# A change to a kernel

A Trainium2 kernel in raw Bass. Each change is traced through the code before it is run; then its result is given, and at the end why.

## The inputs

The reference program's inputs, by name, type and shape:

~~~text
x: float32 [3125, 128]
src: int32 [103125]
dst: int32 [103125]
edge_type_5: int32 [103125]
node_type_5: int32 [3125]
L0_gnn_Wq: float32 [128, 128]
L0_gnn_Wk: float32 [128, 128]
L0_gnn_Wv: float32 [128, 128]
L0_gnn_ln1_g: float32 [128]
L0_gnn_ln1_b: float32 [128]
L0_gnn_ln2_g: float32 [128]
L0_gnn_ln2_b: float32 [128]
L0_gnn_W1: float32 [128, 512]
L0_gnn_b1: float32 [512]
L0_gnn_prelu_w: float32 [512]
L0_gnn_W2: float32 [512, 128]
L0_gnn_b2: float32 [128]
L2_gnn_W_typed: float32 [5, 128, 128]
L2_gnn_al_w: float32 [5, 32, 32]
L2_gnn_ar_w: float32 [5, 32, 32]
L2_gnn_W_res: float32 [128, 128]
L2_gnn_b_res: float32 [128]
L3_gnn_W: float32 [128, 128]
L3_gnn_b: float32 [128]
L3_gnn_lin_W: float32 [128, 128]
L3_gnn_lin_b: float32 [128]
~~~

## The kernel

This version passes the check below. Parts that the changes do not touch are left out, as marked.

~~~python
from contextlib import ExitStack
import concourse.bass as bass
from concourse import mybir
ALU = mybir.AluOpType
ACT = mybir.ActivationFunctionType
AX = mybir.AxisListType
F32 = mybir.dt.float32
BF16 = mybir.dt.bfloat16
I32 = mybir.dt.int32
BIG = 1e30
NEG_SLOPE = 0.2
ROUND = 12582912.0
EPS = 1e-5
class Signals(dict):
    def __init__(self, owner, sem):
        super().__init__()
        self.owner, self.sem = owner, sem
    def __missing__(self, name):
        self[name] = self.sem(f"{self.owner}_{name}")
        return self[name]
def gnn_kernel(nc, a, out):
    N, D = a["x"].shape
    E = a["src"].shape[0]
    LANES = 128
    NT = -(-N // LANES)
    LAST = N - (NT - 1) * LANES
    PAD = NT * LANES
    SLOTS = 6
    RUN = 8
    STEPS = -(-((E + N * (SLOTS - 1)) // SLOTS) // LANES)
    STEPS += STEPS % 2
    HALF = STEPS // 2
    ROWS = LANES * STEPS
    H0 = 8
    H2 = 4
    NTYPE = a["L2_gnn_W_typed"].shape[0]
    FF = a["L0_gnn_W1"].shape[1]
    FC = FF // 128
# ... lines 39 to 44 stand in the diff
    assert EP * EC == E and NB * BATCH == EC
    LO = 64
    RB = -(-(RUN + E + RUN) // RUN)
    RBW = RB * RUN
    FS = 13
# ... lines 50 to 52 left out
    HXW = D + 2 * H2
# ... lines 54 to 57 left out
    EL = ESTEPS * J
    EDGES = LANES * EL
    assert EDGES - EL < E
    with ExitStack() as ctx:
        def sb(name, shape, dt=F32):
            return ctx.enter_context(nc.sbuf_tensor(name, shape, dt))
        def sem(name):
# ... lines 65 to 71 stand in the diff
        kv_d = dram("kv_d", [PAD, 2 * D])
        y_d = [dram(f"y{k}_d", [PAD, D]) for k in range(2)]
        h_d = dram("h_d", [PAD, D + H2])
        hr_d = dram("hr_d", [PAD, H2])
        hre_d = dram("hre_d", [EDGES + PAD, H2])
# ... lines 77 to 82 left out
        X = sb("X", [128, NT, D])
        R = sb("R", [128, NT, D])
# ... lines 85 to 135 left out
        ident = sb("ident", [128, 128])
        before = sb("before", [128, 128])
        ones = sb("ones", [128, 128])
        zeros = sb("zeros", [128, 4 * STEPS])
# ... lines 140 to 144 left out
        line_f = sb("line_f", [128, NT])
        line_i = sb("line_i", [128, NT], I32)
        counts = sb("counts", [128, NT])
# ... lines 148 to 155 stand in the diff
        node_along = R[:, :, :].rearrange("p t d -> p (t d)").bitcast(I32)
        past_first = T1_ends[:, 0:PAD // 2].bitcast(BF16)
        info = sb("info", [128, NT, 4])
        row0_i = sb("row0_i", [128, NT], I32)
# ... lines 160 to 176 left out
        pos_i = sb("pos_i", [128, STEPS], I32)
        low_i = sb("low_i", [128, STEPS], I32)
        high_i = sb("high_i", [128, STEPS], I32)
        low_f = sb("low_f", [128, STEPS])
        high_f = sb("high_f", [128, STEPS])
# ... lines 182 to 188 stand in the diff
        penaltyT_edge = sb("penaltyT_edge", [H0, 128])
        contT_edge = sb("contT_edge", [128, 128])
        cont2_edge = sb("cont2_edge", [128, 1])
        cont_edge = sb("cont_edge", [128, 1])
        fetch_row = [sb(f"fetch_row{b}", [128, FS], I32) for b in range(2)]
        fetched = [sb(f"fetched{b}", [128, FS * RUN], I32) for b in range(2)]
        fetched_f = sb("fetched_f", [128, FS, SLOTS])
# ... lines 196 to 207 stand in the diff
        b1 = sb("b1", [128, FC])
        pw = sb("pw", [128, FC])
        rows_in = {n: sb("row_" + n, [128, D]) for n in
                   ("L0_gnn_ln1_g", "L0_gnn_ln1_b", "L0_gnn_ln2_g", "L0_gnn_ln2_b", "L0_gnn_b2",
                    "L2_gnn_b_res", "L3_gnn_lin_b")}
        Wt_in = sb("Wt_in", [128, NTYPE, D])
# ... lines 214 to 225 stand in the diff
        linT = sb("linT", [128, D])
        eps_c = sb("eps_c", [128, 1])
# ... lines 228 to 242 left out
        Gs = sb("Gs", [128, D + H0])
        EsT = sb("EsT", [128, 256])
        GsT = sb("GsT", [128, 256])
        CT = sb("CT", [128, 256])
        CTx = sb("CTx", [128, 256])
# ... lines 248 to 259 stand in the diff
        shifted_ready, zeros_ready, rowinfo_zeroed = sem("shifted_ready"), sem("zeros_ready"), sem("rowinfo_zeroed")
# ... lines 261 to 266 stand in the diff
        onehots_ready = [sem("onehots_ready0"), sem("onehots_ready1")]
        onehots_used = [sem("onehots_used0"), sem("onehots_used1")]
        rowinfo_scattered, rowinfo_loaded = sem("rowinfo_scattered"), sem("rowinfo_loaded")
        fetch_staged = [sem("fetch_staged0"), sem("fetch_staged1")]
        fetch_landed = [sem("fetch_landed0"), sem("fetch_landed1")]
        fetch_used = [sem("fetch_used0"), sem("fetch_used1")]
        fetch_chain = sem("fetch_chain")
        line_landed = [sem(f"line_landed{k}") for k in range(BUFS)]
        line_counted = sem("line_counted")
        node_tables = sem("node_tables")
        stored_out = sem("stored_out")
        carries_landed = sem("carries_landed")
        LS = {n: Signals(n, sem) for n in ("att0", "sum1", "att2", "sum3")}
        TS = {n: Signals(n, sem) for n in ("proj", "ffn", "typed", "gcn")}
# ... lines 281 to 290 left out
        def event(name):
            family, _, turn = name.partition(" ")
            order = turns.get(family[2:])
            order = attentions if family == "V:EG" else order
            if name[2:] in prepared.get(name[:2], ()):
                family, turn, order = name[:2] + "prepared", name[2:], prepared[name[:2]]
            elif name[-1] in numbered.get(name[2:-1], ""):
                family, turn, order = name[:-1].replace(" ", "_"), name[-1], numbered[name[2:-1]]
            elif order is None or turn not in order:
                family, turn, order = name.replace(" ", "_"), "", ("",)
            if family not in events:
                events[family] = sem("done_" + family.replace(":", "_"))
            return events[family], order.index(turn) + 1
        block = ctx.enter_context(nc.Block())
        def bc(ap, shape):
            return ap.to_broadcast(shape)
        def view(ap, spec, **kw):
            return ap.rearrange(spec, **kw)
        weight_loads = [(Wqkv[:, n * D:(n + 1) * D], a["L0_gnn_W" + "qkv"[n]]) for n in range(3)]
        weight_loads += [(W1[:, :], a["L0_gnn_W1"]), (W2[:, :, :], view(a["L0_gnn_W2"], "(c p) d -> p c d", p=128)),
# ... lines 311 to 338 stand in the diff
                    sp.dma_start(lanes[0:LANES - 1, at:at + EL], view(ends[0:full], "(p c) -> p c", c=EL)).then_inc(lanes_loaded, 16)
                    sp.dma_start(lanes[LANES - 1:LANES, at:at + E - full], view(ends[full:E], "(o c) -> o c", o=1)).then_inc(lanes_loaded, 16)
# ... lines 341 to 345 left out
            for n, w in width.items():
                nothing = {W0: neutral[0], W2_: neutral[1], D: zeros}[w]
                sp.dma_start(state_d[n][stored_rows[n]:, :], zeros[0:1, 0:w]).then_inc(neutral_written, 16)
                sp.dma_start(view(carry_d[n], "(k p) w -> p k w", p=128),
                             nothing[:, 0:w].unsqueeze(1).to_broadcast([128, NT + 1, w])).then_inc(neutral_written, 16)
            pieces = next(r for r in range(1, EL) if EL % r == 0 and EL * H2 // r <= 4 * STEPS)
# ... lines 352 to 362 stand in the diff
                sp.dma_start(view(final_carry[:, 0:NT * w], "p (t w) -> p t w", w=w),
                             view(carry_d[name][0:PAD, :], "(t p) w -> p t w", p=128)).then_inc(carries_landed, 16)
            def edge_state_stores(name):
# ... lines 366 to 368 left out
                at = w if name == "att2" else 0
                with sp.Fori(0, EHALF) as it:
                    for b in range(2):
                        sp.wait_ge(S[f"ready{b}"], it + 2)
                        sp.dma_start(st[:, bass.ds(it * 2 + b, 1), :], run[b][:, at:at + J * w]).then_inc(S[f"stored{b}"], 16)
                bring_carries(name)
            def state_stores(name):
# ... lines 376 to 378 left out
                with sp.Fori(0, HALF) as it:
                    for b in range(2):
                        sp.wait_ge(S["state_ready"], it * 2 + b + 1)
                        sp.dma_start(st[:, bass.ds(it * 2 + b, 1), :], state[b][:, 0:w]).then_inc(S[f"stored{b}"], 16)
                bring_carries(name)
# ... lines 384 to 390 stand in the diff
            sp.dma_start(edge_i[0:EP, :], view(a["src"], "(p c) -> p c", p=EP)).then_inc(ends_loaded[1], 16)
            sp.wait_ge(*event("V:al0"))
            sp.dma_start(al_in[:, :], view(a["L2_gnn_ar_w"], "t i o -> (t i o)").partition_broadcast(128)).then_inc(al_loaded[1], 16)
# ... lines 394 to 400 stand in the diff
            edge_state_stores("att2")
            whole_table("sum3", 1)
            edge_state_stores("sum3")
            sp.wait_ge(*event("V:x3"))
            sp.dma_start(view(out[0:(NT - 1) * 128, :], "(t p) d -> p t d", p=128), X[:, 0:NT - 1, :]).then_inc(stored_out, 16)
            sp.dma_start(out[(NT - 1) * 128:N, :], X[0:LAST, NT - 1, :]).then_inc(stored_out, 16)
            sp.wait_ge(stored_out, 32)
        @block.gpsimd
        def _(pool):
# ... lines 410 to 419 left out
            nc.gpsimd.iota(part_id_i[:, :], pattern=[[0, 1]], base=0, channel_multiplier=1).then_inc(iotas_ready, 1)
            pool.wait_ge(*event("V:lines"))
            for t in range(NT):
                if t >= BUFS:
                    pool.wait_ge(line_counted, t - BUFS + 1)
                nc.gpsimd.indirect_dma_start(out=lines[t % BUFS], out_offset=None, in_=view(a["dst"], "(p c) -> p c", p=EP),
                                             in_offset=bass.IndirectOffsetOnAxis(ap=line_i[:, t:t + 1], axis=0)).then_inc(line_landed[t % BUFS], 16)
            pool.wait_ge(rowinfo_zeroed, 16)
# ... lines 428 to 431 left out
            with pool.Fori(1, FIT + 1) as use:
                for b in range(2):
                    pool.wait_ge(shifted_ready, 32 * RUN)
                    pool.wait_ge(fetch_staged[b], use)
                    pool.wait_ge(fetch_used[b], use)
# ... lines 437 to 442 stand in the diff
                with pool.Fori(1, HALF + 1) as use:
                    for b in range(2):
                        pool.wait_ge(*table_written)
                        pool.wait_ge(S[f"index{b}"], use)
                        pool.wait_ge(S[f"free{b}"], use)
                        if side is not None:
                            nc.gpsimd.indirect_dma_start(out=dst_row[b][:, 0:side.shape[1]], out_offset=None, in_=side,
                                                         in_offset=bass.IndirectOffsetOnAxis(ap=index_cols[b][:, SLOTS:SLOTS + 1], axis=0)).then_inc(S[f"landed{b}"], 16)
                        for j in range(SLOTS):
                            nc.gpsimd.indirect_dma_start(out=gathered[b][:, j * w:(j + 1) * w], out_offset=None, in_=table,
                                                         in_offset=bass.IndirectOffsetOnAxis(ap=index_cols[b][:, j:j + 1], axis=0)).then_inc(S[f"landed{b}"], 16)
                finish(name, HALF, last_i, carry_to_i)
            def edge_steps(name, table, table_written):
                S = LS[name]
                w = table.shape[1]
                with pool.Fori(1, EHALF + 1) as use:
                    for b in range(2):
                        pool.wait_ge(*table_written)
                        pool.wait_ge(S[f"index{b}"], use)
                        pool.wait_ge(S[f"ready{b}"], use)
                        for j in range(J):
                            nc.gpsimd.indirect_dma_start(out=gathered[b][:, j * w:(j + 1) * w], out_offset=None, in_=table,
                                                         in_offset=bass.IndirectOffsetOnAxis(ap=index_cols[b][:, j:j + 1], axis=0)).then_inc(S[f"landed{b}"], 16)
                finish(name, EHALF, last_edge_i, carry_to_edge_i)
            def finish(name, half, last_i, carry_to_i):
# ... lines 468 to 472 left out
                pool.wait_ge(*event("V:steps " + name))
                for t in range(NT):
                    nc.gpsimd.indirect_dma_start(out=final_state[:, t * w:(t + 1) * w], out_offset=None, in_=state_d[name],
                                                 in_offset=bass.IndirectOffsetOnAxis(ap=last_i[:, t:t + 1], axis=0)).then_inc(S["final_landed"], 16)
# ... lines 477 to 503 stand in the diff
            def steps(name, H, scale):
                S = LS[name]
                per = 16 * (SLOTS + (1 if H else 0))
                for b in range(2):
                    nc.scalar.copy(index_cols[b][:, 0:SLOTS + 1], IX[:, b, :]).then_inc(S[f"index{b}"], 1)
                def pair(it):
                    for b in range(2):
                        act.wait_ge(S[f"landed{b}"], (it + 1) * per)
                        nc.scalar.copy(index_cols[b][:, 0:SLOTS + 1], IX[:, bass.ds(it * 2 + (b + 2), 1), :]).then_inc(S[f"index{b}"], 1)
                        if H:
                            act.wait_ge(S["diffs"], it * 2 + b + 1)
                            nc.scalar.activation(expd[:, 0:(SLOTS + 1) * H], diff[:, 0:(SLOTS + 1) * H], ACT.Exp, scale=scale).then_inc(S["exps"], 1)
                loop(act, HALF, pair)
                exps_of_carries(name, H, scale)
            def edge_steps(name, H):
                S = LS[name]
                for b in range(2):
                    nc.scalar.copy(index_cols[b][:, 0:J], src_lanes[:, b * J:(b + 1) * J]).then_inc(S[f"index{b}"], 1)
                def pair(it):
                    for b in range(2):
                        act.wait_ge(S[f"landed{b}"], (it + 1) * (16 * J))
                        nc.scalar.copy(index_cols[b][:, 0:J], src_lanes[:, bass.ds(it * (2 * J) + (b + 2) * J, J)]).then_inc(S[f"index{b}"], 1)
                        if H:
                            act.wait_ge(S["diffs"], it * 2 + b + 1)
                            nc.scalar.activation(expd[:, 0:2 * J * H], diff[:, 0:2 * J * H], ACT.Exp).then_inc(S["exps"], 1)
                loop(act, EHALF, pair)
                exps_of_carries(name, H, 1.0)
            def exps_of_carries(name, H, scale):
                if H:
                    act.wait_ge(*event("V:md " + name))
                    done(nc.scalar.activation(me[:, 0:2 * H], md[:, 0:2 * H], ACT.Exp, scale=scale), "me " + name)
# ... lines 535 to 550 stand in the diff
                    act.wait_ge(fetch_used[b], it + 1)
                    nc.scalar.copy(fetch_row[b][:, :], table_row[:, bass.ds(it * (2 * FS) + b * FS, FS)]).then_inc(fetch_staged[b], 1)
            loop(act, FIT, fetch)
# ... lines 554 to 556 left out
            act.wait_ge(*event("V:IX"))
            act.wait_ge(lanes_loaded, 16 * 7)
# ... lines 559 to 588 stand in the diff
            def done(ins, name):
                ins.then_inc(event("P:" + name)[0], 1)
# ... lines 591 to 593 left out
            def batch(n):
                for b in range(2):
                    pe.wait_ge(onehots_ready[b], n + 1)
                    for c in range(HA[b]):
                        for u in range(2):
                            mm = nc.tensor.matmul(ps[4][LO * u:LO * (u + 1), 0:NT], oh_lo[b][0:EP, c, :],
                                                  oh_hi[b][0:EP, c, u * NT:(u + 1) * NT], start=False, stop=False)
                    mm.then_inc(onehots_used[b], 1)
            def close_counts():
# ... lines 603 to 630 stand in the diff
            done(nc.tensor.transpose(ps[0][0:4, 0:128], carry4[:, :], ident[:, :]), "lane top")
            pe.wait_ge(*event("V:lane excl"))
            done(nc.tensor.transpose(ps[0][:, 0:4], lane_excl[:, :], ident[0:4, 0:4]), "lane excl")
            pe.wait_ge(*event("V:cont"))
            nc.tensor.transpose(ps[0][0:H0, 0:128], penalty[:, :], ident[:, :])
# ... lines 636 to 649 left out
            def carries(name, H):
                F = D + H
                if H:
                    pe.wait_ge(*event("V:steps " + name))
# ... lines 654 to 663 left out
                else:
                    pe.wait_ge(*event("V:steps " + name))
                    done(nc.tensor.transpose(ps[1][:, 0:128], state[1][:, 0:D], ident[:, :]), "EG " + name)
                pe.wait_ge(*event("V:CTx " + name))
                mm = nc.tensor.transpose(ps[0][:, 0:D], CTx[:, 0:128], ident[:, :])
                if H:
                    mm = nc.tensor.transpose(ps[0][:, D:F], CTx[0:H, 128:256], ident[0:H, 0:H])
# ... lines 671 to 720 stand in the diff
            n_done = [0]
            def done(ins, name=None):
# ... lines 723 to 733 left out
            dve.wait_ge(iotas_ready, 1)
# ... lines 735 to 866 left out
            for t in range(NTYPE):
                v.tensor_copy(view(Wcat[:, t * HXW:t * HXW + D], "p (k h) -> p h k", h=H2), view(Wt_in[:, t, :], "p (h k) -> p h k", h=H2))
                for g in range(2):
                    done(v.tensor_tensor(view(Wprod[:, :], "p (h k) -> p h k", h=H2), view(Wt_in[:, t, :], "p (h k) -> p h k", h=H2),
# ... lines 871 to 876 stand in the diff
            done(last)
            dve.wait_ge(ends_loaded[1], 16)
            v.tensor_scalar(part_i[0:EP, :], edge_i[0:EP, :], LO - 1, None, ALU.bitwise_and)
            done(v.tensor_scalar(edge_i[0:EP, :], edge_i[0:EP, :], LO.bit_length() - 1, None, ALU.arith_shift_right))
# ... lines 881 to 890 left out
            def fetch(it):
                for b in range(2):
# ... lines 893 to 895 left out
                    at = it * (2 * FS) + b * FS
                    v.tensor_scalar(fetched_f[:, :, :], view(fetched[b][:, :], "p (k s) -> p k s", s=RUN)[:, :, 0:SLOTS], -float(N), None, ALU.add).then_inc(fetch_chain, 1)
                    dve.wait_ge(fetch_chain, it * 4 + (2 * b + 1))
                    v.tensor_tensor(fetched_f[:, :, :], fetched_f[:, :, :], VALID[:, bass.ds(at, FS), :], ALU.mult).then_inc(fetch_chain, 1)
                    dve.wait_ge(fetch_chain, it * 4 + (2 * b + 2))
                    v.tensor_scalar(IX[:, bass.ds(at, FS), 0:SLOTS], fetched_f[:, :, :], float(N), None, ALU.add).then_inc(fetch_used[b], 1)
# ... lines 902 to 916 left out
            before_lane, first, last_of, after_lane = (dst_lanes_f[:, c:c + 1] for c in (0, 1, EL, EL + 1))
# ... lines 918 to 936 left out
            def attention_steps(name, H, U):
                S = LS[name]
                F = D + H
# ... lines 940 to 944 left out
                def pair(it):
# ... lines 946 to 950 left out
                    for b in range(2):
# ... lines 952 to 958 left out
                        value = g[:, :, D:]
                        link(v.tensor_tensor(sc, sc, bc(BOUND[:, bass.ds(i, 1), :].rearrange("p o j -> p (o j)").unsqueeze(2), [128, SLOTS, H]), ALU.min))
                        link(v.tensor_reduce(top[:, 0:H], view(sc, "p j h -> p h j"), AX.X, ALU.max))
                        wait(dve, S[f"stored{b}"], it * 16)
                        link(v.scalar_tensor_tensor(new[:, F:F + H], old[:, F:F + H], same_bound[:, bass.ds(i, 1)], top[:, 0:H], ALU.min, ALU.max))
                        v.scalar_tensor_tensor(diff[:, 0:H], old[:, F:F + H], same_bound[:, bass.ds(i, 1)], new[:, F:F + H], ALU.min, ALU.subtract)
                        v.tensor_tensor(view(diff[:, H:(SLOTS + 1) * H], "p (j h) -> p j h", h=H), sc,
                                        bc(new[:, F:F + H].unsqueeze(1), [128, SLOTS, H]), ALU.subtract).then_inc(S["diffs"], 1)
# ... lines 967 to 980 left out
            def edge_attention_steps(name, H, U):
                S = LS[name]
                F = D + H
# ... lines 984 to 1061 left out
            def carries(name, H, U):
                F = D + H
# ... lines 1064 to 1099 left out
            def merge_softmax(name, H, U, target):
                F = D + H
# ... lines 1102 to 1142 left out
            attention_steps("att0", H0, D // H0)
# ... lines 1144 to 1148 left out
            def ffn_hidden(t, second_of):
                dve.wait_ge(S["first"], t + 1)
                p1 = view(ps[1][:, :], "p (c n) -> p c n", c=FC)
                v.tensor_tensor(hb[:, :, :], p1, bc(b1[:, :].unsqueeze(2), [128, FC, 128]), ALU.add).then_inc(S["read"], 1)
                dve.wait_ge(S["read"], t + 1)
                v.scalar_tensor_tensor(hn[:, :, :], hb[:, :, :], 0.0, bc(pw[:, :].unsqueeze(2), [128, FC, 128]), ALU.min, ALU.mult).then_inc(S["chain"], 1)
# ... lines 1155 to 1157 left out
                v.scalar_tensor_tensor(view(hT[:, :], "p (c n) -> p c n", c=FC), hb[:, :, :], 0.0, hn[:, :, :], ALU.max, ALU.add).then_inc(S["hidden"], 1)
                dve.wait_ge(S["hidden"], t + 1)
            def ffn_result(t):
                dve.wait_ge(S["second"], t + 1)
                v.tensor_tensor(R[:, bass.ds(t, 1), :], R[:, bass.ds(t, 1), :], ps[2][:, 0:D].unsqueeze(1), ALU.add).then_inc(S["result"], 1)
# ... lines 1163 to 1167 left out
            dve.wait_ge(S["result"], NT)
# ... lines 1169 to 1172 left out
            def gcn_sum(name, k):
# ... lines 1174 to 1182 left out
                done(v.tensor_tensor(R[:, :, :], fs, over_nodes(dis[k]), ALU.mult), "agg3" if k else "agg1")
            gcn_sum("sum1", 0)
# ... lines 1185 to 1199 stand in the diff
                        ins = v.scalar_tensor_tensor(dest[:, :], bank[:, at:at + HXW], mask, hx[:, :], ALU.mult, ALU.add)
                    if k < NTYPE - 1:
# ... lines 1202 to 1208 stand in the diff
            dve.wait_ge(S["second"], NT)
            done(v.tensor_tensor(R[:, :, :], R[:, :, :], T1[:, :, :], ALU.add))
            done(v.tensor_tensor(R[:, :, :], R[:, :, :], over_tiles(rows_in["L2_gnn_b_res"]), ALU.add))
            done(v.tensor_scalar(R[:, :, :], R[:, :, :], 0.0, None, ALU.max))
            done(v.tensor_tensor(X[:, :, :], X[:, :, :], R[:, :, :], ALU.add))
            next_x("x2")
            after_pe("linT")
# ... lines 1216 to 1224 stand in the diff
NAMES = ("x", "src", "dst", "node_type_5", "L0_gnn_Wq", "L0_gnn_Wk", "L0_gnn_Wv", "L0_gnn_ln1_g",
         "L0_gnn_ln1_b", "L0_gnn_ln2_g", "L0_gnn_ln2_b", "L0_gnn_W1", "L0_gnn_b1", "L0_gnn_prelu_w",
         "L0_gnn_W2", "L0_gnn_b2", "L2_gnn_W_typed", "L2_gnn_al_w", "L2_gnn_ar_w", "L2_gnn_W_res",
         "L2_gnn_b_res", "L3_gnn_W", "L3_gnn_b", "L3_gnn_lin_W", "L3_gnn_lin_b")
# ... lines 1229 to 1241 left out
~~~

## The check

Each version is built for the chip and then run in the instruction-level simulator with its race detector on. The run must end, and the outputs must be finite and agree with the reference within bounds. A version can fail by a data race, a semaphore race, a deadlock, NaN or inf, wrong values, a read of memory that it has not written, or a refusal by the build. The simulator fills memory that was never written with NaN and refuses most reads of bytes that still belong to an earlier tile.

## Change 1, to the kernel above

~~~diff
--- before.py
+++ after.py
@@ -39,6 +39,7 @@
     EP = 125
     EC = E // EP
     NB = 25
+    assert NB == NT
     BUFS = 4
     BATCH = EC // NB
     HA = (BATCH - BATCH // 2, BATCH // 2)
@@ -65,7 +66,9 @@
             return ctx.enter_context(nc.semaphore(name))
         def dram(name, shape, dt=F32):
             return nc.dram_tensor(name, shape, dt).ap()
-        ps = [ctx.enter_context(nc.psum_tensor(f"ps{i}", [128, 512], F32)) for i in range(6)]
+        ps = [ctx.enter_context(nc.psum_tensor(f"ps{i}", [128, 512], F32)) for i in range(8)]
+        turned_in = (ps[0], ps[7])
+        product_in = ((ps[1], ps[2], ps[5]), (ps[3], ps[4], ps[6]))
         shifted = dram("shifted_sources", [RUN * RB, RUN], I32)
         rowinfo_d = dram("rowinfo_d", [ROWS + PAD, 4])
         q_d = dram("q_d", [PAD, D])
@@ -148,8 +151,6 @@
         node_f = sb("node_f", [128, NT])
         edge_starts = sb("edge_starts", [128, NT + 1])
         ones_b = sb("ones_b", [128, 1], BF16)
-        following = sb("following", [128, 128])
-        corner = sb("corner", [128, 128])
         is_first = sb("is_first", [128, 1])
         lines = [gathered[k // 2][:, (k % 2) * EC:(k % 2 + 1) * EC].bitcast(I32) for k in range(BUFS)]
         smaller = lo_b
@@ -182,7 +183,6 @@
         table_row = sb("table_row", [128, STEPS])
         cont = sb("cont", [128, 1])
         cont2 = sb("cont2", [128, 1])
-        wide = sb("wide", [128, 128])
         penalty = sb("penalty", [128, H0])
         penaltyT = sb("penaltyT", [H0, 128])
         contT = sb("contT", [128, 128])
@@ -196,12 +196,13 @@
         dis = [sb(f"dis{k}", [128, NT]) for k in range(2)]
         outdeg = sb("outdeg", [128, NT])
         row_ok = sb("row_ok", [128, 1])
-        xs = sb("xs", [128, 128])
-        xT = sb("xT", [128, 128])
+        xs = [sb(f"xs{b}", [128, 128]) for b in range(2)]
+        xT = [sb(f"xT{b}", [128, 128]) for b in range(2)]
         hT = sb("hT", [128, FC * 128])
         hb = sb("hb", [128, FC, 128])
         hn = sb("hn", [128, FC, 128])
-        proj = sb("proj", [128, 3 * D])
+        wide, Wprod, following, corner = (hn[:, c, :] for c in range(4))
+        proj = [sb(f"proj{b}", [128, 3 * D]) for b in range(2)]
         Wqkv = sb("Wqkv", [128, 3 * D])
         W1 = sb("W1", [128, FF])
         W2 = sb("W2", [128, FC, D])
@@ -214,12 +215,11 @@
         alr = sb("alr", [128, 2, NTYPE, 32])
         al_in = finals[:, 0:NTYPE * 32 * 32]
         Wcat = sb("Wcat", [128, NTYPE * HXW + D])
-        Wprod = sb("Wprod", [128, D])
         ntype_i = sb("ntype_i", [128, NT], I32)
         ntype_f = sb("ntype_f", [128, NT])
         type_mask = sb("type_mask", [128, NT, NTYPE])
         hx = sb("hx", [128, HXW])
-        hx2 = sb("hx2", [128, HXW])
+        hx2 = [sb(f"hx2{b}", [128, HXW]) for b in range(2)]
         W3 = sb("W3", [128, D])
         b3 = sb("b3", [128, 1])
         lin_in = sb("lin_in", [128, D])
@@ -248,12 +248,20 @@
         carry_row = sb("carry_row", [128, W0])
         assert ROWS * 1.0 < 2 ** 23
         def wait(eng, signal, value):
-            if not (isinstance(value, int) and value == 0):
+            if not (isinstance(value, int) and value <= 0):
                 eng.wait_ge(signal, value)
         def loop(eng, n, turn):
             turn(0)
             with eng.Fori(1, n) as i:
                 turn(i)
+        def tiles(eng, turn):
+            turn(0, 0)
+            turn(1, 1)
+            with eng.Fori(1, NT // 2) as it:
+                for b in range(2):
+                    turn(it * 2 + b, b)
+            if NT % 2:
+                turn(NT - 1, 0)
         x_loaded, weights_loaded = sem("x_loaded"), sem("weights_loaded")
         al_loaded = [sem("al_loaded0"), sem("al_loaded1")]
         ends_loaded = [sem("dst_loaded"), sem("src_loaded")]
@@ -261,6 +269,7 @@
         iotas_ready = sem("iotas_ready")
         neutral_written = sem("neutral_written")
         lanes_loaded = sem("lanes_loaded")
+        types_loaded = sem("types_loaded")
         hr_loaded, hr_scattered, hr_entered, score_ends_loaded = (sem("hr_loaded"), sem("hr_scattered"), sem("hr_entered"),
                                                                   sem("score_ends_loaded"))
         dve_done = sem("dve_done")
@@ -311,28 +320,24 @@
                          (b1[:, :], view(a["L0_gnn_b1"], "(c p) -> p c", p=128)),
                          (pw[:, :], view(a["L0_gnn_prelu_w"], "(c p) -> p c", p=128)),
                          (b3[:, :], view(a["L3_gnn_b"], "(p o) -> p o", o=1)),
-                         (ntype_i[:, 0:NT - 1], view(a["node_type_5"][0:(NT - 1) * 128], "(t p) -> p t", p=128)),
-                         (ntype_i[0:LAST, NT - 1:NT], view(a["node_type_5"][(NT - 1) * 128:N], "(p o) -> p o", o=1)),
-                         (Wt_in[:, :, :], view(a["L2_gnn_W_typed"], "t i o -> i t o")),
                          (Wcat[:, NTYPE * HXW:], a["L2_gnn_W_res"]), (W3[:, :], a["L3_gnn_W"]),
-                         (lin_in[:, :], a["L3_gnn_lin_W"])]
+                         (lin_in[:, :], a["L3_gnn_lin_W"]), (Wt_in[:, :, :], view(a["L2_gnn_W_typed"], "t i o -> i t o"))]
         weight_loads += [(tile[:, :], a[n].partition_broadcast(128)) for n, tile in rows_in.items()]
+        type_loads = [(ntype_i[:, 0:NT - 1], view(a["node_type_5"][0:(NT - 1) * 128], "(t p) -> p t", p=128)),
+                         (ntype_i[0:LAST, NT - 1:NT], view(a["node_type_5"][(NT - 1) * 128:N], "(p o) -> p o", o=1))]
         @block.sync
         def _(sp):
             sp.dma_start(view(edge_i[0:EP, :], "p c -> p c"), view(a["dst"], "(p c) -> p c", p=EP)).then_inc(ends_loaded[0], 16)
             sp.dma_start(X[:, 0:NT - 1, :], view(a["x"][0:(NT - 1) * 128, :], "(t p) d -> p t d", p=128)).then_inc(x_loaded, 16)
-            sp.wait_ge(iotas_ready, 1)
-            sp.dma_start(X[0:LAST, NT - 1, :], a["x"][(NT - 1) * 128:N, :]).then_inc(x_loaded, 16)
-            flat = view(shifted, "a b -> (a b)")
-            for s in range(RUN):
-                at = s * RBW + RUN - s
-                sp.dma_start(view(flat[at:at + E], "(p c) -> p c", p=EP), view(a["src"], "(p c) -> p c", p=EP)).then_inc(shifted_ready, 16)
-                tail = flat[at + E:(s + 1) * RBW]
-                sp.dma_start(view(tail, "(o c) -> o c", o=1), zeros[0:1, 0:tail.shape[0]].bitcast(I32)).then_inc(shifted_ready, 16)
-            sp.dma_start(view(rowinfo_d[0:ROWS, :], "(p i) c -> p (i c)", p=128), zeros[:, :]).then_inc(rowinfo_zeroed, 16)
             with nc.allow_non_contiguous_dma(reason="a few short parameter columns"):
                 for tile, source in weight_loads:
                     sp.dma_start(tile, source).then_inc(weights_loaded, 16)
+            sp.wait_ge(iotas_ready, 1)
+            sp.dma_start(X[0:LAST, NT - 1, :], a["x"][(NT - 1) * 128:N, :]).then_inc(x_loaded, 16)
+            sp.dma_start(view(rowinfo_d[0:ROWS, :], "(p i) c -> p (i c)", p=128), zeros[:, :]).then_inc(rowinfo_zeroed, 16)
+            with nc.allow_non_contiguous_dma(reason="a column a tile"):
+                for tile, source in type_loads:
+                    sp.dma_start(tile, source).then_inc(types_loaded, 16)
             full = EL * (LANES - 1)
             with nc.allow_non_contiguous_dma(reason="one neighbour per lane"):
                 for lanes, at, ends in ((src_lanes, 0, a["src"]), (dst_lanes, 1, a["dst"])):
@@ -352,11 +357,13 @@
             sp.dma_start(view(hre_d[0:EDGES, :], "(p r c) w -> p r (c w)", p=128, r=pieces),
                          zeros[:, 0:EL * H2 // pieces].unsqueeze(1).to_broadcast([128, pieces, EL * H2 // pieces])).then_inc(neutral_written, 16)
             def tile_tables(S, parts):
-                with sp.Fori(0, NT) as t:
+                def write(t, b):
                     sp.wait_ge(S["result"], t + 1)
-                    for table, tile in parts:
-                        sp.dma_start(table[bass.ds(t * 128, 128), :], tile).then_inc(S["written"], 16)
-                sp.wait_ge(S["written"], 16 * NT * len(parts))
+                    for table, tile in parts[b]:
+                        sp.dma_start(table[bass.ds(t * 128, 128), :], tile).then_inc(S[f"written{b}"], 16)
+                tiles(sp, write)
+                for b in range(2):
+                    sp.wait_ge(S[f"written{b}"], 32 * ((NT + 1 - b) // 2))
             def bring_carries(name):
                 w = width[name]
                 sp.wait_ge(LS[name]["carry_scattered"], 16)
@@ -384,7 +391,7 @@
             def whole_table(name, k):
                 sp.wait_ge(*event("V:table " + name))
                 sp.dma_start(view(y_d[k], "(t p) d -> p t d", p=128), T1[:, :, :]).then_inc(LS[name]["table"], 16)
-            tile_tables(TS["proj"], [(q_d, proj[:, 0:D]), (kv_d, proj[:, D:])])
+            tile_tables(TS["proj"], [((q_d, proj[b][:, 0:D]), (kv_d, proj[b][:, D:])) for b in range(2)])
             sp.wait_ge(rowinfo_scattered, 16 * NT)
             sp.dma_start(view(rowinfo[:, :, :], "p i c -> p (i c)"), view(rowinfo_d[0:ROWS, :], "(p i) c -> p (i c)", p=128)).then_inc(rowinfo_loaded, 16)
             sp.wait_ge(*event("V:first ends"))
@@ -394,7 +401,7 @@
             state_stores("att0")
             whole_table("sum1", 0)
             edge_state_stores("sum1")
-            tile_tables(TS["typed"], [(h_d, hx2[:, 0:D + H2]), (hr_d, hx2[:, D + H2:])])
+            tile_tables(TS["typed"], [((h_d, hx2[b][:, 0:D + H2]), (hr_d, hx2[b][:, D + H2:])) for b in range(2)])
             sp.dma_start(hr_all[:, :, :], view(hr_d, "(t p) w -> p t w", p=128)).then_inc(hr_loaded, 16)
             sp.wait_ge(hr_scattered, 16 * NT)
             sp.dma_start(score_ends, view(hre_d[0:EDGES, :], "(p e) h -> p e h", p=128)).then_inc(score_ends_loaded, 16)
@@ -437,6 +444,9 @@
                     for k in range(FS):
                         nc.gpsimd.indirect_dma_start(out=fetched[b][:, k * RUN:(k + 1) * RUN], out_offset=None, in_=shifted,
                                                      in_offset=bass.IndirectOffsetOnAxis(ap=fetch_row[b][:, k:k + 1], axis=0)).then_inc(fetch_landed[b], 16)
+            def tables_written(S):
+                for b in range(2):
+                    pool.wait_ge(S[f"written{b}"], 32 * ((NT + 1 - b) // 2))
             def steps(name, table, side, table_written):
                 S = LS[name]
                 w = table.shape[1]
@@ -477,27 +487,44 @@
                 pool.wait_ge(*event("V:carry " + name))
                 nc.gpsimd.indirect_dma_start(out=carry_d[name], out_offset=bass.IndirectOffsetOnAxis(ap=carry_to_i[:, 0:1], axis=0),
                                              in_=carry_row[:, 0:w], in_offset=None).then_inc(S["carry_scattered"], 16)
-            steps("att0", kv_d, q_d, (TS["proj"]["written"], 32 * NT))
+            tables_written(TS["proj"])
+            steps("att0", kv_d, q_d, (TS["proj"]["written0"], 32 * ((NT + 1) // 2)))
             edge_steps("sum1", y_d[0], (LS["sum1"]["table"], 16))
+            tables_written(TS["typed"])
             pool.wait_ge(hr_loaded, 16)
             for t in range(NT):
                 nc.gpsimd.indirect_dma_start(out=hre_d, out_offset=bass.IndirectOffsetOnAxis(ap=first_edge_i[:, t:t + 1], axis=0),
                                              in_=hr_all[:, t, :], in_offset=None).then_inc(hr_scattered, 16)
             nc.gpsimd.indirect_dma_start(out=hr_enter[:, :], out_offset=None, in_=hr_d,
                                          in_offset=bass.IndirectOffsetOnAxis(ap=dst_lanes[:, 1:2], axis=0)).then_inc(hr_entered, 16)
-            edge_steps("att2", h_d, (TS["typed"]["written"], 32 * NT))
+            edge_steps("att2", h_d, (TS["typed"]["written0"], 32 * ((NT + 1) // 2)))
             edge_steps("sum3", y_d[1], (LS["sum3"]["table"], 16))
         @block.scalar
         def _(act):
             def done(ins, name):
                 ins.then_inc(event("A:" + name)[0], 1)
-            def turn(S, source):
-                def one(t):
-                    nc.scalar.copy(xs[:, :], source[:, bass.ds(t, 1), :]).then_inc(S["staged"], 1)
+            act.wait_ge(iotas_ready, 1)
+            flat = view(shifted, "a b -> (a b)")
+            for s in range(RUN):
+                at = s * RBW + RUN - s
+                nc.scalar.dma_start(view(flat[at:at + E], "(p c) -> p c", p=EP), view(a["src"], "(p c) -> p c", p=EP)).then_inc(shifted_ready, 16)
+                tail = flat[at + E:(s + 1) * RBW]
+                nc.scalar.dma_start(view(tail, "(o c) -> o c", o=1), zeros[0:1, 0:tail.shape[0]].bitcast(I32)).then_inc(shifted_ready, 16)
+            def turned_tiles(S, source, use):
+                def stage(t, b):
+                    nc.scalar.copy(xs[b][:, :], source[:, bass.ds(t, 1), :]).then_inc(S["staged"], 1)
+                def one(t, b):
+                    if not (isinstance(t, int) and t == NT - 1):
+                        stage(t + 1, 1 - b)
                     act.wait_ge(S["turned"], t + 1)
-                    wait(act, S["first"], t)
-                    nc.scalar.copy(xT[:, :], ps[0][:, 0:128]).then_inc(S["xT"], 1)
-                return one
+                    wait(act, S["first"], t - 1)
+                    nc.scalar.copy(xT[b][:, :], turned_in[b][:, 0:128]).then_inc(S["xT"], 1)
+                    if use and not (isinstance(t, int) and t == 0):
+                        use(t - 1, 1 - b)
+                stage(0, 0)
+                tiles(act, one)
+                if use:
+                    use(NT - 1, (NT - 1) % 2)
             def sqrt_var(name):
                 act.wait_ge(*event("V:var " + name))
                 done(nc.scalar.activation(sd[:, :], var[:, :], ACT.Sqrt, bias=eps_c[:, 0:1]), "sd " + name)
@@ -535,16 +562,14 @@
                     act.wait_ge(*event("V:fd " + name))
                     done(nc.scalar.activation(fe[:, 0:2 * NT * H], fd[:, 0:2 * NT * H], ACT.Exp, scale=scale), "fe " + name)
             act.wait_ge(x_loaded, 32)
-            one_proj = turn(TS["proj"], X)
-            def project(t):
+            def project(t, b):
                 S = TS["proj"]
-                one_proj(t)
                 act.wait_ge(S["first"], t + 1)
-                wait(act, S["written"], t * 32)
-                nc.scalar.copy(proj[:, 0:2 * D], ps[1][:, 0:2 * D])
-                nc.scalar.copy(view(proj[:, 2 * D:], "p (d h) -> p h d", h=H0),
-                               view(ps[1][:, 2 * D:3 * D], "p (h d) -> p h d", h=H0)).then_inc(S["result"], 1)
-            loop(act, NT, project)
+                wait(act, S[f"written{b}"], (t - b) * 16)
+                nc.scalar.copy(proj[b][:, 0:2 * D], product_in[b][0][:, 0:2 * D])
+                nc.scalar.copy(view(proj[b][:, 2 * D:], "p (d h) -> p h d", h=H0),
+                               view(product_in[b][0][:, 2 * D:3 * D], "p (h d) -> p h d", h=H0)).then_inc(S["result"], 1)
+            turned_tiles(TS["proj"], X, project)
             act.wait_ge(*event("V:table rows"))
             def fetch(it):
                 for b in range(2):
@@ -559,30 +584,26 @@
             steps("att0", H0, float(1.0 / (D ** 0.5)))
             sqrt_var("ln1")
             act.wait_ge(*event("V:ln1"))
-            loop(act, NT, turn(TS["ffn"], R))
+            turned_tiles(TS["ffn"], R, None)
             sqrt_var("ln2")
             sqrt_var("x0")
             edge_steps("sum1", 0)
             sqrt_var("x1")
             act.wait_ge(*event("V:x1"))
-            one = turn(TS["typed"], X)
-            def typed(t):
-                one(t)
+            def residual(t, b):
                 act.wait_ge(TS["typed"]["first"], t + 1)
-                nc.scalar.copy(R[:, bass.ds(t, 1), :], ps[5][:, 0:D]).then_inc(TS["typed"]["second"], 1)
-            loop(act, NT, typed)
+                nc.scalar.copy(R[:, bass.ds(t, 1), :], product_in[b][2][:, 0:D]).then_inc(TS["typed"]["second"], 1)
+            turned_tiles(TS["typed"], X, residual)
             edge_steps("att2", H2)
             sqrt_var("x2")
             edge_steps("sum3", 0)
             act.wait_ge(*event("V:agg3"))
-            one = turn(TS["gcn"], R)
-            S = TS["gcn"]
-            def gcn(t):
-                one(t)
+            def relu(t, b):
+                S = TS["gcn"]
                 act.wait_ge(S["first"], t + 1)
-                wait(act, S["second"], t)
-                nc.scalar.activation(hT[:, 0:128], ps[1][:, 0:128], ACT.Relu, bias=b3[:, 0:1]).then_inc(S["hidden"], 1)
-            loop(act, NT, gcn)
+                wait(act, S["second"], t - 1)
+                nc.scalar.activation(hT[:, b * 128:(b + 1) * 128], product_in[b][0][:, 0:128], ACT.Relu, bias=b3[:, 0:1]).then_inc(S["hidden"], 1)
+            turned_tiles(TS["gcn"], R, relu)
             sqrt_var("x3")
         @block.tensor
         def _(pe):
@@ -603,28 +624,34 @@
                 for u in range(2):
                     mm = nc.tensor.matmul(ps[4][LO * u:LO * (u + 1), 0:NT], zero_b[:, 0:LO], zero_b[:, 0:NT], start=False, stop=True)
                 done(mm, "hist")
-            def turn(S, t):
-                pe.wait_ge(S["staged"], t + 1)
-                wait(pe, S["xT"], t)
-                nc.tensor.transpose(ps[0][:, 0:128], xs[:, :], ident[:, :]).then_inc(S["turned"], 1)
-                pe.wait_ge(S["xT"], t + 1)
+            def turned_tiles(S, product):
+                def flip(t, b):
+                    pe.wait_ge(S["staged"], t + 1)
+                    wait(pe, S["xT"], t - 1)
+                    nc.tensor.transpose(turned_in[b][:, 0:128], xs[b][:, :], ident[:, :]).then_inc(S["turned"], 1)
+                def one(t, b):
+                    if not (isinstance(t, int) and t == NT - 1):
+                        flip(t + 1, 1 - b)
+                    pe.wait_ge(S["xT"], t + 1)
+                    product(t, b)
+                flip(0, 0)
+                tiles(pe, one)
             pe.wait_ge(*event("V:past first"))
             for t in range(NT):
                 mm = nc.tensor.matmul(ps[3][:, t:t + 1], past_first[0:EP, t * 128:(t + 1) * 128], ones_b[0:EP, :], start=True, stop=True)
             done(mm, "lines")
             pe.wait_ge(*event("V:consts"))
             pe.wait_ge(weights_loaded, 16 * len(weight_loads))
-            def project(t):
+            def project(t, b):
                 S = TS["proj"]
-                turn(S, t)
-                wait(pe, S["result"], t)
-                nc.tensor.matmul(ps[1][:, 0:3 * D], xT[:, :], Wqkv[:, :], start=True, stop=True).then_inc(S["first"], 1)
-            loop(pe, NT, project)
+                wait(pe, S["result"], t - 1)
+                nc.tensor.matmul(product_in[b][0][:, 0:3 * D], xT[b][:, :], Wqkv[:, :], start=True, stop=True).then_inc(S["first"], 1)
+            turned_tiles(TS["proj"], project)
+            pe.wait_ge(TS["proj"]["result"], NT)
             pe.wait_ge(*event("V:edge starts"))
             nc.tensor.matmul(ps[3][:, 0:NT], following[:, :], edge_starts[:, 0:NT], start=True, stop=False)
             done(nc.tensor.matmul(ps[3][:, 0:NT], corner[:, :], edge_starts[:, 1:NT + 1], start=False, stop=True), "edge ends")
             pe.wait_ge(*event("V:deg rows"))
-            pe.wait_ge(TS["proj"]["result"], NT)
             nc.tensor.matmul(ps[0][:, 0:2 * NT], before[:, :], deg_rows[:, :], start=True, stop=True)
             done(nc.tensor.matmul(ps[1][:, 0:2 * NT], ones[:, :], deg_rows[:, :], start=True, stop=True), "sums")
             pe.wait_ge(*event("V:lane top"))
@@ -671,50 +698,50 @@
                 done(mm, "C " + name)
             carries("att0", H0)
             S = TS["ffn"]
-            def ffn_first(t):
-                turn(S, t)
+            def ffn_first(t, b):
                 wait(pe, S["read"], t)
                 for c in range(FC):
-                    mm = nc.tensor.matmul(ps[1][:, c * 128:(c + 1) * 128], W1[:, c * 128:(c + 1) * 128], xT[:, :], start=True, stop=True)
+                    mm = nc.tensor.matmul(ps[1][:, c * 128:(c + 1) * 128], W1[:, c * 128:(c + 1) * 128], xT[b][:, :], start=True, stop=True)
                 mm.then_inc(S["first"], 1)
+                if not (isinstance(t, int) and t == 0):
+                    ffn_second(t - 1)
             def ffn_second(t):
                 pe.wait_ge(S["hidden"], t + 1)
                 wait(pe, S["result"], t)
                 for c in range(FC):
                     mm = nc.tensor.matmul(ps[2][:, 0:D], hT[:, c * 128:(c + 1) * 128], W2[:, c, :], start=(c == 0), stop=(c == FC - 1))
                 mm.then_inc(S["second"], 1)
-            ffn_first(0)
-            ffn_first(1)
-            ffn_second(0)
-            with pe.Fori(2, NT) as t:
-                ffn_first(t)
-                ffn_second(t - 1)
+            turned_tiles(S, ffn_first)
             ffn_second(NT - 1)
             carries("sum1", 0)
             S = TS["typed"]
             pe.wait_ge(*event("V:Wcat"))
-            def typed(t):
+            def typed(t, b):
                 S = TS["typed"]
-                turn(S, t)
-                wait(pe, S["result"], t)
-                wait(pe, S["second"], t)
-                nc.tensor.matmul(ps[1][:, 0:3 * HXW], xT[:, :], Wcat[:, 0:3 * HXW], start=True, stop=True)
-                nc.tensor.matmul(ps[2][:, 0:2 * HXW], xT[:, :], Wcat[:, 3 * HXW:5 * HXW], start=True, stop=True)
-                nc.tensor.matmul(ps[5][:, 0:D], xT[:, :], Wcat[:, 5 * HXW:], start=True, stop=True).then_inc(S["first"], 1)
-            loop(pe, NT, typed)
+                first_types, last_types, residual = product_in[b]
+                wait(pe, S["result"], t - 1)
+                wait(pe, S["second"], t - 1)
+                nc.tensor.matmul(first_types[:, 0:3 * HXW], xT[b][:, :], Wcat[:, 0:3 * HXW], start=True, stop=True)
+                nc.tensor.matmul(last_types[:, 0:2 * HXW], xT[b][:, :], Wcat[:, 3 * HXW:5 * HXW], start=True, stop=True)
+                nc.tensor.matmul(residual[:, 0:D], xT[b][:, :], Wcat[:, 5 * HXW:], start=True, stop=True).then_inc(S["first"], 1)
+            turned_tiles(TS["typed"], typed)
             carries("att2", H2)
             pe.wait_ge(*event("V:x2"))
             done(nc.tensor.transpose(ps[0][:, 0:128], lin_in[:, :], ident[:, :]), "linT")
             carries("sum3", 0)
-            def gcn(t):
+            def gcn(t, b):
                 S = TS["gcn"]
-                turn(S, t)
-                wait(pe, S["hidden"], t)
-                nc.tensor.matmul(ps[1][:, 0:128], W3[:, :], xT[:, :], start=True, stop=True).then_inc(S["first"], 1)
+                wait(pe, S["hidden"], t - 1)
+                nc.tensor.matmul(product_in[b][0][:, 0:128], W3[:, :], xT[b][:, :], start=True, stop=True).then_inc(S["first"], 1)
+                if not (isinstance(t, int) and t == 0):
+                    gcn_second(t - 1, 1 - b)
+            def gcn_second(t, b):
+                S = TS["gcn"]
                 pe.wait_ge(S["hidden"], t + 1)
-                wait(pe, S["result"], t)
-                nc.tensor.matmul(ps[2][:, 0:D], hT[:, 0:128], linT[:, :], start=True, stop=True).then_inc(S["second"], 1)
-            loop(pe, NT, gcn)
+                wait(pe, S["result"], t - 1)
+                nc.tensor.matmul(product_in[b][1][:, 0:D], hT[:, b * 128:(b + 1) * 128], linT[:, :], start=True, stop=True).then_inc(S["second"], 1)
+            turned_tiles(TS["gcn"], gcn)
+            gcn_second(NT - 1, (NT - 1) % 2)
         @block.vector
         def _(dve):
             v = nc.vector
@@ -871,6 +898,7 @@
                                          bc(alr[:, g, t, :].unsqueeze(1), [128, H2, 32]), ALU.mult))
                     done(v.tensor_reduce(Wcat[:, t * HXW + D + g * H2:t * HXW + D + (g + 1) * H2],
                                          view(Wprod[:, :], "p (h k) -> p h k", h=H2), AX.X, ALU.add), "Wcat" if (t, g) == (NTYPE - 1, 1) else None)
+            dve.wait_ge(types_loaded, 16 * len(type_loads))
             done(v.tensor_copy(ntype_f[:, :], ntype_i[:, :]))
             for t in range(NTYPE):
                 last = v.tensor_scalar(type_mask[:, :, t], ntype_f[:, :], float(t), None, ALU.is_equal)
@@ -1185,15 +1213,16 @@
             done(v.tensor_tensor(X[:, :, :], X[:, :, :], R[:, :, :], ALU.add))
             next_x("x1")
             S = TS["typed"]
-            def typed(t):
+            def typed(t, b):
                 S = TS["typed"]
+                wait(dve, S["result"], t)
                 dve.wait_ge(S["first"], t + 1)
                 for k in range(NTYPE):
-                    bank, at = (ps[1], k * HXW) if k < 3 else (ps[2], (k - 3) * HXW)
+                    bank, at = (product_in[b][0], k * HXW) if k < 3 else (product_in[b][1], (k - 3) * HXW)
                     mask = view(type_mask[:, :, :], "p t k -> p (t k)")[:, bass.ds(t * NTYPE + k, 1)]
-                    dest = hx2 if k == NTYPE - 1 else hx
+                    dest = hx2[b] if k == NTYPE - 1 else hx
                     if k == NTYPE - 1:
-                        wait(dve, S["written"], t * 32)
+                        wait(dve, S[f"written{b}"], (t - b) * 16)
                     if k == 0:
                         ins = v.tensor_scalar(dest[:, :], bank[:, at:at + HXW], mask, None, ALU.mult)
                     else:
@@ -1202,7 +1231,7 @@
                         ins.then_inc(S["chain"], 1)
                         dve.wait_ge(S["chain"], t * (NTYPE - 1) + (k + 1))
                 ins.then_inc(S["result"], 1)
-            loop(dve, NT, typed)
+            tiles(dve, typed)
             edge_attention_steps("att2", H2, D // H2)
             carries("att2", H2, D // H2)
             merge_softmax("att2", H2, D // H2, view(T1[:, :, :], "p t (u h) -> p t u h", h=H2))
@@ -1216,9 +1245,10 @@
             done(v.tensor_copy(linT[:, :], ps[0][:, 0:128]))
             gcn_sum("sum3", 1)
             S = TS["gcn"]
-            with dve.Fori(0, NT) as t:
+            def add(t, b):
                 dve.wait_ge(S["second"], t + 1)
-                v.tensor_tensor(X[:, bass.ds(t, 1), :], X[:, bass.ds(t, 1), :], ps[2][:, 0:D].unsqueeze(1), ALU.add).then_inc(S["result"], 1)
+                v.tensor_tensor(X[:, bass.ds(t, 1), :], X[:, bass.ds(t, 1), :], product_in[b][1][:, 0:D].unsqueeze(1), ALU.add).then_inc(S["result"], 1)
+            tiles(dve, add)
             dve.wait_ge(S["result"], NT)
             done(v.tensor_tensor(X[:, :, :], X[:, :, :], over_tiles(rows_in["L3_gnn_lin_b"]), ALU.add))
             layernorm(X, "x3")
~~~

### Trace

1. The hunks, in diff order.
   - `assert NB == NT`.
   - `ps` grows from 6 to 8 banks; `turned_in` = banks 0, 7; `product_in` = banks (1,2,5) and (3,4,6).
   - `following`, `corner`, `wide`, `Wprod` become slices of `hn`; `xs`, `xT`, `proj`, `hx2` become pairs.
   - `wait` skips integers <= 0; `tiles` is new; `types_loaded` is new.
   - Weight loads move ahead of the `iotas_ready` wait, the type loads are split off, and the `shifted` writes move to the Scalar queue.
   - `tile_tables` uses `written0` and `written1`; `tables_written` is added on gpsimd.
   - Scalar and tensor use `turned_tiles` for proj, ffn, typed and gcn, with uses one tile late.
   - The wait for proj `result` moves ahead of the edge-ends matmuls.
   - Vector: `types_loaded` wait, `typed` and `add` over two bank sets.

2. PSUM size. Each tensor is 512 fp32 = 2 KiB, one bank. Eight fill the 8 banks of the Trainium skill's PSUM page exactly. No other PSUM tensor is printed. Product widths: 3*D = 384, 3*HXW = 3*136 = 408, 2*HXW = 272. All fit below 512.

3. The loop `tiles`. The assert gives NT = NB = 25. The turns are (0,0), (1,1), then `Fori(1, 12)` gives 2..23 with b = t mod 2, then (24,0). `stage(t + 1, 1 - b)` at t=23 stages tile 24; at the integer t=24 it is skipped. Every tile appears once.

4. Does `stage` overwrite `xs` before its transpose is done? At t=0 it fills `xs[1]`, unused. At t=1 it fills `xs[0]` with tile 2, after `act.wait_ge(S["turned"], t + 1)` of t=0 saw turned >= 1. At t=12 tile 13 enters `xs[1]` after turned >= 12, so flip 11 is complete. At t=23 tile 24 follows turned >= 23. Closed.

5. `xT[b]` and the turned banks. Tile 2 enters `xT[0]` after first >= 1, the product of tile 0. `flip(2)` writes bank 0 after xT >= 1, the copy of tile 0. `flip(24)` waits xT >= 23, the copy of tile 22. While scalar copies bank 0, the tensor engine writes bank 7. For ffn, `first` sits on the last of the FC matmuls, and matmuls complete in program order by the skill's TensorE page. Closed.

6. Can proj deadlock? Tensor in turn t: flip(t+1) needs staged t+2, issued as scalar enters turn t. Entering it needs use(t-2), hence first >= t-1, from tensor turn t-2. Then xT >= t+1 needs turned >= t+1 (flip in turn t-1) and first >= t-1. The product needs result >= t-1, from use(t-2) in scalar turn t-1. No cycle. At the end scalar calls `use(24, 0)`: first reaches 25 in tensor turn 24.

7. proj buffers. `wait(act, S[f"written{b}"], (t - b) * 16)`: tile 2 wants written0 >= 32, tile 3 wants written1 >= 32, tile 24 wants 384 = 12 earlier tiles * 32. Could two in-flight tiles mix their increments? SP issues tile t's two DMAs only after result >= t+1, and scalar produced that after both earlier DMAs of the same buffer had landed. Every wait therefore takes the full count. Final counts: 32*13 = 416 and 32*12 = 384, over 13 even and 12 odd tiles. In the first loop trip the delayed use is tile 1, with runtime value (1-1)*16 = 0, already satisfied and not negative.

8. gpsimd `steps` repeats only the `written0` wait in its loop. Is `written1` covered? `tables_written(TS["proj"])` waits 416 and 384 before the loop, on the same engine that issues the gathers. For typed both waits stand before `hr_loaded`, the scatters and `edge_steps("att2"...)`. Closed.

9. Bank 3 before proj. Tensor issues "lines" into `ps[3][:, t:t + 1]`, then waits `V:consts` and the weights, and project(1) now writes `ps[3][:, 0:384]`. Does the reader of "lines" finish first? The vector lines that read bank 3 and signal `consts` are left out. If the read precedes `consts`, it is ordered; otherwise no printed wait orders it. The printed code shows no fault, so this stays an open risk. After proj, `pe.wait_ge(TS["proj"]["result"], NT)` protects bank 3 against the edge-ends matmul and banks 0 and 1 against the later ones.

10. Bank 4 holds the histogram with `start=False`. proj touches only `turned_in`, banks 0 and 7, and `product_in[b][0]`, banks 1 and 3, so it leaves bank 4 alone. typed and gcn reach bank 4 only after `V:x1` and `V:agg3` have released the staged tiles. Closed for the printed uses.

11. `hn` aliases. `ps[1]` viewed as "p (c n)" with n = 128 and 512 columns makes FC = 4, so four slices exist, each 128 wide and disjoint. Do they live when ffn writes `hn`? `following` and `corner` are read for edge ends; `Wprod` is last used for `Wcat`, before `attention_steps("att0"...)` on vector. ffn's `hn` write needs first from ffn, after the tensor engine's edge-ends matmuls in its program. `wide` has no printed use. Closed on the printed lines. SBUF grows by 512+512+1536+544 = 3104 bytes and loses 2048, a small net growth.

12. ffn. Old order: first 0, first 1, second 0, first 2, second 1. New: `ffn_first(0)`; `ffn_first(1)` then `ffn_second(0)`; and on, ending `ffn_second(24)`. Same order, with flips inserted. The single bank 1 still has `wait(pe, S["read"], t)`, bank 2 has `result`. `R[:, t]` is staged well before vector adds to it, since second(t) depends on that stage.

13. typed. Vector keeps a single `hx`: does tile t+1, k=0 overwrite it under tile t's last read? The new `wait(dve, S["result"], t)` orders that. Chain values are 4t+k+1: at t=24 the last is 100. `hx2[b]` waits `written{b}` >= (t-b)*16. Tensor waits result >= t-1 and second >= t-1, so vector and scalar have both left set b of tile t-2. Residual banks 5 and 6 alternate. Scalar writes `R` and stages `X`, separate tensors.

14. gcn. relu(t) writes half b of `hT` after second >= t-1, so tile t-2's matmul has read it. gcn(t) writes `product_in[b][0]` after hidden >= t-1. gcn_second(t-1) needs result >= t-2, so tile t-3 has left its bank. Cycle check: scalar turn t issues xT(t), then relu(t-1), which needs second >= t-2, produced in tensor turn t-2; tensor turn t then sees hidden >= t. The tail: gcn turn 24 does second(23) after hidden 24; relu(24) has first 25 and second >= 23; `gcn_second(24, 0)` follows hidden 25. Vector `add` reads the same bank by parity. Closed.

15. Loads. The moved weight DMAs fill their destinations whole, and their readers still wait for all of `weights_loaded`. `ntype_i` still loads after `iotas_ready`, as a possible fill of its last column would need, and vector waits 32 before `ntype_f`. The scalar `shifted` writes wait `iotas_ready` as SP did before reading `zeros`; gpsimd waits 32*RUN = 256 = 16 DMAs * 16. The Scalar queue is a legal HWDGE issuer in the skill's DMA page.

16. Weighing. No printed line yields a cycle, a short count or an unordered access. The riskiest new access is project(1) on bank 3 after "lines", gated in print only by `V:consts`, whose place is left out. Among the fully printed ones, the reuse of `xT` and the products closes by `wait(act, S["first"], t - 1)` and `wait(pe, S["result"], t - 1)`. The forecast is a pass, with a race on bank 3 as the main alternative.

Verdict before the run: it passes the check (chance of passing: 77 in 100).

### Result

The version passed the check.

## Why change 1 passed

A near version failed with a data race:

~~~text
RaceCondition: Single-core race (core 0)
WRITE(hx) without proper synchronization with prior op READ(hx) which is DVE instruction #3204, but this WRITE is only synchronized with DVE instructions through #3203.
Prior Instruction I-4125 : DVE TensorScalarPtr wait:S[typed_chain]>=4 out=[dt.float32@hx20_set:[[136, 128], [1, 136]]] in=[dt.float32@ps2_set+136:[[512, 128], [1, 136]], dt.float32@type_mask_set+4:[[125, 128], [1, 1]], dt.float32@hx_set:[[136, 128], [1, 136]]] op0=AluOpType.mult reverse0=False op1=AluOpType.add reverse1=False apply_transpose=False is_tensor_scalar_addr=False is_scalar_tensor_tensor=True is_tensor_tensor_scan=False negate_second_output=False  update:S[typed_result]++1
[cut]
~~~

From that version to this one:

~~~diff
--- before.py
+++ after.py
@@ -1216,4 +1216,5 @@
             def typed(t, b):
                 S = TS["typed"]
+                wait(dve, S["result"], t)
                 dve.wait_ge(S["first"], t + 1)
                 for k in range(NTYPE):
~~~

The easiest place to break is the single `hx` tile in the vector `typed` stage. In the earlier passing kernel, tensor ran `wait(pe, S["result"], t)` before tile t's products. The vector wait `dve.wait_ge(S["first"], t + 1)` therefore also implied that tile t-1's last vector instruction was complete. With two bank sets, tensor waits only for `result` >= t-1, so `first` no longer says this about tile t-1. The added `wait(dve, S["result"], t)` restores it before `hx` is written with k=0.

The near version lacks only that line. Its message names the prior reader: it waits `S[typed_chain]>=4`, reads `hx_set`, `ps2_set` and `type_mask_set+4`, writes `hx20_set` and increments `S[typed_result]`. That is tile 0's k=4 instruction. The unordered write of `hx` is likely tile 1's k=0, since the message does not print it. The chain waits cover only k=0 to 3.

The deciding rule comes from the message: vector program order alone does not order this write after the read. The Trainium skill measures stale same-engine read-after-write on this engine. The chip effect of the near version was not run.

The trace in hindsight. The forecast was right. Step 13 decided it: it asked about the single `hx` and closed it with `wait(dve, S["result"], t)`. Recounted: the last chain value is 4*24+3+1 = 100, and `written` finals are 416 and 384. Step 16 ranked bank 3 first and did not list the `hx` line among its closers.

Step 9 left the reader of "lines" against project(1) open, and the pass settles that for the simulator only. Steps 9, 10, 11 and 15 rest partly on left-out lines: the bank readers, the uses of `wide`, and vector's wait on `weights_loaded`.

To carry over. When a producer's wait is loosened from t to t-1 for double buffering, check each scratch tile that stays single, such as `hx`, for ordering it had only through that wait, even between instructions of one engine.
